# Hybrid network: convolutions, two attention stages and two mixture-of-experts feed-forward layers

A Trainium2 kernel in raw Bass, and a series of changes to it. Each change is traced through the code, then its result is given.

The kernel places one stream per engine, and semaphores order the streams: the sync engine loads weights and gate rows, the tensor engine multiplies into the eight banks of `ps`, and the scalar, vector and gpsimd engines evacuate, activate and scale. The two expert layers, `ffn2_pe` and `ffn3_pe`, walk `CHUNKS * EXP2` = 32 and `CHUNKS * EXP3` = 64 chunks of 512 tokens. For each chunk `hidden` fills `ps` banks, an activation and a gate product leave the result in one of eight `hid` buffers, and `output` adds it into bank 6 or 7. Counting semaphores such as `f2_act`, `f2_hid_ready` and `f2_out_chunk` say how many chunks each stage has finished. Gate values go out to DRAM and come back broadcast over all partitions into three `gate_rows` slots.

## The kernel

This version passes the check below. Parts that the changes do not touch are left out, as marked.

~~~python
from contextlib import ExitStack
import math
import numpy as np
import concourse.bass as bass
from concourse import mybir
F32 = mybir.dt.float32
F32R = mybir.dt.float32r
BF16 = mybir.dt.bfloat16
ALU = mybir.AluOpType
ACT = mybir.ActivationFunctionType
AX = mybir.AxisListType
P = 128
B, C, IMG = 8, 64, 16
N = IMG * IMG
G, J, U = 2, B // 2, N // P
TILES = B * U
TOK = B * N
IC = 32
POOLED = N // 4
HEADS = 8
EXP2, EXP3, HID = 8, 16, 128
CHUNK = 512
CHUNKS = TOK // CHUNK
CT = CHUNK // P
BLK = 32
NB = N // BLK
LEVELS = 3
THETA = 10000.0
PAD = IMG + 2
EPS_BN, EPS_LN, EPS_VAR, EPS_L2 = 1e-5, 1e-5, 1e-6, 1e-8
PAIRS = G * HEADS // 2
NEWTON = (J - 1) * PAIRS
HIDDEN_SCORE = -30000.0
VECS = ["bpg", "bt", "bw", "gamma", "beta", "b11", "b12", "b13", "b21", "b22", "b23",
        "g1", "be1", "m1", "v1", "g2", "be2", "m2", "v2", "a1", "a2"]
VI = {n: i for i, n in enumerate(VECS)}
CONSTS = [("ident", P), ("halfavg", P), ("cos", 256), ("sin", 256), ("lower", P), ("expand", U * P),
# ... lines 38 to 43 left out
NCONST = _at
# ... lines 45 to 53 left out
def constants():
    out = np.zeros((P, NCONST), np.float32)
    def put(name, a):
        at, w = CO[name]
        a = np.asarray(a, np.float32)
        out[:a.shape[0], at:at + w] = a.reshape(a.shape[0], w)
# ... lines 60 to 65 left out
    def rope(t):
        t = t.astype(np.float32).reshape(U, P, 1, half).repeat(4, axis=2)
        return t.transpose(1, 0, 2, 3)
# ... lines 69 to 84 left out
    def by_tile(a):
        return np.asarray(a, np.float32).reshape(U, P, -1).transpose(1, 0, 2)
    put("basis", by_tile(haar @ haar[::BLK].T))
    put("inblock", by_tile(np.tile(onehot, (1, U * B))))
# ... lines 89 to 99 left out
    put("newton", np.tile(np.stack([-f * f, 2 * f], axis=1).reshape(1, -1), (P, 1)))
    put("scale", by_tile(1.0 / np.sqrt(float(C)) / np.sqrt(tok + 1.0)))
    return out
def hybrid_kernel(nc, io, out):
    ctx = ExitStack()
    with ctx:
        def sb(name, shape, dt=F32):
            return ctx.enter_context(nc.sbuf_tensor(name, shape, dt))
        sems = {}
        def S(name):
            if name not in sems:
                sems[name] = ctx.enter_context(nc.semaphore(name))
            return sems[name]
        consts = sb("consts", [P, NCONST])
        vec = sb("vec", [P, len(VECS)])
        def con(name):
            at, w = CO[name]
            return consts[:, at:at + w]
        def v_(name):
            return vec[:, VI[name]:VI[name] + 1]
        ident = con("ident")
        x0 = sb("x0", [P, J * N])
        def over(at, name, shape, dt=F32):
            return nc.alloc_sbuf_tensor_at(name, shape, dt, offset=at)
        at_early = nc.sbuf_base
        early = sb("early", [P, 2 * EXP3 * 2 * HID])
        early_at = [0]
        def from_early(rows, words):
            at = early_at[0]
            early_at[0] += words
            return early[0:rows, at:at + words]
# ... lines 131 to 144 left out
        QK = theta_qk[:, :].rearrange("p (a t h c) -> p a t h c", a=2, t=TILES, h=2)
# ... lines 146 to 152 left out
        R = f_both[:, :].rearrange("p a t (h c) -> p (a t h c)", h=2).rearrange(
# ... lines 154 to 171 left out
        T = sb("T", [P, TILES, C])
# ... lines 173 to 175 left out
        XS = sb("XS", [P, TILES * P], F32R)
# ... lines 177 to 179 left out
        AH = sb("AH", [P, HEADS, 2, C], F32R)
        AL = sb("AL", [P, HEADS, 2, C], F32R)
        GH = sb("GH", [P, HEADS * C], F32R)
        GL = sb("GL", [P, HEADS * C], F32R)
# ... lines 184 to 186 left out
        KH, KL = (keys_gates[:, s * 4 * N:(s + 1) * 4 * N].rearrange("p (k h n) -> p k h n", k=2, h=2)
# ... lines 188 to 220 left out
        gates_row2 = nc.dram_tensor("gates_row2", [EXP2, TOK], F32, kind="Internal").ap()
        gates_row3 = nc.dram_tensor("gates_row3", [EXP3, TOK], F32, kind="Internal").ap()
# ... lines 223 to 225 left out
        gate_rows = [pT[:].rearrange("p k u n -> p (k u n)"), vproj[:].rearrange("p g u n -> p (g u n)"),
                     over(at_keys, "gate_row_keys", [P, TOK])[:]]
        hid_more = sb("hid_more", [P, 2, CHUNK])
        hid = [hid_al[:, 0, :], hid_al[:, 1, :], hid_g[:, 0, :], hid_g[:, 1, :],
# ... lines 230 to 255 left out
        ps = ctx.enter_context(nc.psum_tensor("ps", [P, 8, 512], F32))
        def banks(a, b):
            return ps[:, a:b, :].rearrange("p a n -> p (a n)")
        def upto(eng, name, j, a_round, more):
            if isinstance(j, int) and j * a_round + more <= 0:
                return
            eng.wait_ge(S(name), j * a_round + more)
        def gate_slot(which, e):
            so_far = sum(f % 3 == e % 3 for f in range(EXP2)) if which == 3 else 0
            return e % 3, so_far + e // 3 + 1
        def attention_steps(eng, step, in_loop=None):
# ... lines 267 to 277 left out
            def step(ins):
                done[0] += 1
                ins.then_inc(S(name), 1)
                eng.wait_ge(S(name), done[0])
            return step
        block = ctx.enter_context(nc.Block())
        def split_high(act, stack, bank, p, signal):
            for odd in range(2):
                h = slice(C * odd, C * odd + C)
                act.activation(tiles_of(stack, p, odd)[h], ps[h, bank, 0:2 * P].rearrange("p (t n) -> p t n", n=P),
                               ACT.Copy).then_inc(S(signal), 1)
        def split_low(dve, stack, bank, p, high, so_far, signal):
            for odd in range(2):
                h, o = slice(C * odd, C * odd + C), slice(C * (1 - odd), C * (1 - odd) + C)
                dve.wait_ge(S(high), so_far + 2 * p + odd + 1)
                ins = dve.tensor_tensor(tiles_of(stack, p, odd)[o], ps[h, bank, 0:2 * P].rearrange("p (t n) -> p t n", n=P),
                                        tiles_of(stack, p, odd)[h].bitcast(F32), ALU.subtract)
            ins.then_inc(S(signal), 1)
        def tiles_of(stack, p, odd):
            return stack[:, p * CHUNK:(p + 1) * CHUNK].rearrange("p (t o n) -> p t o n", o=2, n=P)[:, :, odd, :]
        @block.sync
        def _(sp):
            def load(dst, src, name):
                sp.dma_start(dst, src).then_inc(S(name), 16)
            load(w0[:], io["w0"], "l0_loaded")
            load(x0[:], io["x"], "l0_loaded")
            load(vec[:], io["vec"], "vec_loaded")
            load(wwT[:], io["wwT"], "ww_loaded")
            load(w3T[:], io["w3T"], "l1_loaded")
            load(w1T[:], io["w1T"], "l1_loaded")
            load(w3n[:], io["w3n"], "l1_loaded")
            load(w1n[:], io["w1n"], "l1_loaded")
            load(nsA[:], io["q3"][0:C, :], "ns_loaded")
            load(nsAT[:], io["q3T"], "ns_loaded")
            load(consts[:], io["consts"], "consts_loaded")
            load(wqT[:], io["wqT"], "attn_loaded")
            load(wkT[:], io["wkT"], "attn_loaded")
            load(wvT[:], io["wvT"], "attn_loaded")
            load(wu[:], io["wu"], "attn_loaded")
            load(bu[:], io["bu"], "attn_loaded")
            load(wq3[:], io["q3"], "l3_loaded")
            load(wv3[:], io["wv3"], "l3_loaded")
            load(wo3T[:], io["wo3T"], "l3_loaded")
            load(gw2[:], io["gw2"], "gate_loaded")
            load(gb2[:], io["gb2"], "gate_loaded")
            load(gw3[:], io["gw3"], "gate_loaded")
            load(gb3[:], io["gb3"], "gate_loaded")
            sp.wait_ge(S("b2_zeroed"), 1)
            for half in range(2):
                load(b2two[C * half:C * half + EXP2, :], io["b2"], "out_loaded")
            load(w2raw[:], io["f2_in"].rearrange("(e p) n -> p e n", p=P)[:, :, 0:HID], "w2_loaded")
            load(out2[:], io["f2_out"].rearrange("(e p) n -> p e n", p=P), "out_loaded")
            load(out3[:], io["f3_out"].rearrange("(e p) n -> p e n", p=P), "out_loaded")
            sp.wait_ge(S("folded"), 2)
            sp.wait_ge(S("wsign_ready"), 4)
            sp.wait_ge(S("f_shifted"), 2)
            sp.wait_ge(S("wy_ready"), 2)
            load(w3raw[:], io["f3_in"].rearrange("(e p) n -> p e n", p=P)[:, :, 0:2 * HID], "w3_loaded")
            for which, experts, rows in ((2, EXP2, gates_row2), (3, EXP3, gates_row3)):
                sp.wait_ge(S("gT_ready"), 2 * (which - 1))
                for o in range(2):
                    sp.dma_start(rows.rearrange("e (q o n) -> o e q n", o=2, n=P)[o],
                                 gT[C * o:C * o + experts]).then_inc(S("gates_stored"), 16)
                sp.wait_ge(S("gates_stored"), 32 * (which - 1))
                for e in range(experts):
                    slot, _ = gate_slot(which, e)
                    if e >= 3:
                        sp.wait_ge(S(f"f{which}_hid_ready"), CHUNKS * (e - 2))
                    for half in range(2):
                        at = slice(half * TOK // 2, (half + 1) * TOK // 2)
                        sp.dma_start(gate_rows[slot][:, at], rows[e:e + 1, at].broadcast_to([P, TOK // 2])).then_inc(
                            S(f"gate_row{slot}_{half}"), 16)
            for half in range(2):
                sp.wait_ge(S(("out_ready_act", "out_ready_vec")[half]), 1)
                s = slice(half * 512, (half + 1) * 512)
                sp.dma_start(out[:, s], yfin[:, s]).then_inc(S("stored"), 16)
            sp.wait_ge(S("stored"), 32)
        def split_weights(gp, hl, raw, experts, loaded, high, split):
            gp.wait_ge(S(loaded), 16)
            for k, e in enumerate(experts):
                gp.tensor_copy(hl[:, 0, e], raw[:, e]).then_inc(S(high), 1)
                gp.wait_ge(S(high), k + 1)
                gp.tensor_tensor(hl[:, 1, e], raw[:, e], hl[:, 0, e].bitcast(F32),
                                 ALU.subtract).then_inc(S(split), 1)
        def ln_pool(gp, n):
            gp.wait_ge(S("ln_mean"), n + 1)
            gp.tensor_tensor(xn[:, 8:16], T[:, 8:16], lnc[:, 1, 8:16].unsqueeze(2).broadcast_to([P, 8, C]),
                             ALU.subtract).then_inc(S("ln_centred"), 1)
        def projection_bank(q):
            return (q // 2 + 4) % 8
        def by_round(a, half):
            return a[:, half * 512:(half + 1) * 512].rearrange("p (j r) -> p j r", j=J // 2)
        def queries_keys(a, half):
            return QK[:, a, 8 * half:8 * half + 8].rearrange("p (j r) h c -> p j (r h c)", j=J // 2)
        def rotary(name):
            return con(name).unsqueeze(1).broadcast_to([P, J // 2, 256])
        def l3_pool(gp):
            gp.wait_ge(S("consts_loaded"), 16)
# ... lines 376 to 382 left out
            gp.tensor_tensor(m_d[:].rearrange("p (t c) -> p t c", c=C), V3[:],
                             pdia[:].unsqueeze(2).broadcast_to([P, TILES, C]),
                             ALU.mult).then_inc(S("diag_done"), 1)
        def attention_pool(gp):
            def scale_rows(j, n):
                upto(gp, "rowinv_ready", j, 2 * PAIRS, n + 1)
                gp.tensor_tensor(prob[:, n % 4], prob[:, n % 4],
                                 rowinv[:, n % 4, :].unsqueeze(2).broadcast_to([P, U, N]),
                                 ALU.mult).then_inc(S("p_scaled"), 1)
            def newton_z(j, s):
                gp.wait_ge(S("ns_factors"), j + 1)
                upto(gp, "nsy_ready", j, PAIRS, s + 1)
                gp.tensor_tensor(nsZ[:], ident[0:C, 0:C], nscoef[:, s, 1:2].broadcast_to([C, C]),
                                 ALU.mult).then_inc(S("nsz_ready"), 1)
            def step(j, k, there):
                if not isinstance(j, int):
                    newton_z(j, k - 2)
                if there(k + 1):
                    scale_rows(j, 2 * k + 2)
                    scale_rows(j, 2 * k + 3)
            gp.wait_ge(S("consts_loaded"), 16)
            attention_steps(gp, step)
        @block.gpsimd
        def _(gp):
            gp.memset(phi[:], 0.0).then_inc(S("blocks_zeroed"), 1)
            gp.memset(gw[:], 0.0).then_inc(S("blocks_zeroed"), 1)
            gp.memset(sgn[:], 0.0).then_inc(S("pads_zeroed"), 1)
            gp.memset(w3s[:], 0.0).then_inc(S("pads_zeroed"), 1)
            gp.memset(w1s[:], 0.0).then_inc(S("pads_zeroed"), 1)
            gp.memset(zeros[:], 0.0).then_inc(S("zeros_ready"), 1)
            gp.wait_ge(S("zeros_ready"), 1)
            gp.memset(ones64[:], 1.0).then_inc(S("ones_ready"), 1)
            gp.memset(b2two[:], 0.0).then_inc(S("b2_zeroed"), 1)
            gp.memset(gates[:], 0.0).then_inc(S("gates_zeroed"), 1)
            gp.wait_ge(S("attn_loaded"), 80)
            split_weights(gp, w2hl, w2raw, [slice(0, EXP2)], "w2_loaded", "w2_high", "w2_split")
            ln_pool(gp, 0)
            gp.wait_ge(S("ln_normalised"), 4)
            for u in range(2):
                t8 = T[:, 8 * u:8 * u + 8, :]
                gp.tensor_tensor(t8, t8, bu[:].unsqueeze(1).broadcast_to([P, 8, C]),
                                 ALU.add).then_inc(S("t_biased"), 1)
            attention_pool(gp)
            ln_pool(gp, 1)
            split_weights(gp, w3hl, w3raw, [slice(e, e + 4) for e in range(0, EXP3, 4)], "w3_loaded", "w3_high", "w3_split")
            ln_pool(gp, 2)
            l3_pool(gp)
            ln_pool(gp, 3)
            for kk in range(CHUNKS * EXP3):
                e, c = kk // CHUNKS, kk % CHUNKS
                slot, filled = gate_slot(3, e)
                gp.wait_ge(S(f"gate_row{slot}_{c // 2}"), 16 * filled)
                gp.wait_ge(S("f3_glu"), kk + 1)
                gp.tensor_tensor(hid[kk % 8], hid[kk % 8], gate_rows[slot][:, c * CHUNK:(c + 1) * CHUNK],
                                 ALU.mult).then_inc(S("f3_hid_ready"), 1)
        def stream_half(b):
            return T[:, 8 * b:8 * b + 8, :].rearrange("p (h i) c -> p i h c", h=2)
        def turned_half(b):
            return ps[:, b, :].rearrange("p (i h c) -> p i h c", i=4, h=2)
        def ln_act(act, n, table_after=None):
            act.wait_ge(S("ln_var"), n + 1)
            act.activation(lnc[:, 6, :], lnc[:, 5, :], ACT.Sqrt).then_inc(S("ln_std"), 1)
            if table_after:
                act.preload_act_table(table_after)
# ... lines 447 to 449 left out
        def gate_act(act, n, first_chunks):
            experts = (EXP2, EXP3)[n]
            act.wait_ge(S("gate_shifted"), n + 1)
            act.activation(gexp[:, :, 0:experts], logit[:, :, 0:experts],
                           ACT.Exp).then_inc(S("gate_exp"), 1)
            act.preload_act_table((ACT.Gelu, ACT.Silu)[n])
            first_chunks()
            for b in range(2):
                act.wait_ge(S("gates_transposed"), 2 * n + b + 1)
                act.activation(gT[:, 4 * b:4 * b + 4].rearrange("p q n -> p (q n)"), ps[:, 4 + b, :],
                               ACT.Copy).then_inc(S("gT_ready"), 1)
        def transposed_copy(eng, j, n):
# ... lines 462 to 470 left out
            def key_high(j, k):
                upto(act, "k_projected", j, PAIRS, k + 1)
                upto(act, "scores_ready", j, 2 * PAIRS, 2 * k - 2)
                act.activation(KH[:, k % 2].rearrange("p h n -> p (h n)"), ps[:, 0, :],
                               ACT.Copy).then_inc(S("kh_ready"), 1)
# ... lines 476 to 482 left out
            def value_copy(j, m, u):
                upto(act, "v_projected", j, G * U, U * m + u + 1)
                upto(act, "pv_done", j, PAIRS, PAIRS + 4 * m - 4)
                act.activation(vproj[:, m % 2, u, :], ps[:, 7, :], ACT.Copy).then_inc(S("v_ready"), 1)
            def out_copy(j, m):
                upto(act, "pv_done", j, PAIRS, PAIRS + 4 * m + 4)
                upto(act, "out_turned", j, G, G + m)
                act.activation(outT[:], ps[:, 5, 0:N], ACT.Copy).then_inc(S("outT_ready"), 1)
# ... lines 491 to 507 left out
        def _(act):
# ... lines 509 to 515 left out
            for g in range(G):
                h = slice(C * g, C * g + C)
                act.activation(w3s[h, :, h], w3T[h], ACT.Sign).then_inc(S("wsign_ready"), 1)
                act.activation(w1s[h, h], w1T[h], ACT.Sign).then_inc(S("wsign_ready"), 1)
# ... lines 520 to 542 left out
            def positive(p, so_far):
                s = slice(p * 512, (p + 1) * 512)
                act.wait_ge(S("prelu_in"), so_far + p + 1)
                act.activation(vb[:, s], va[:, s], ACT.Relu).then_inc(S("positive_ready"), 1)
# ... lines 547 to 561 left out
            def gelu(kk):
                e = kk // CHUNKS
                act.wait_ge(S("f2_h_ready"), kk + 1)
                if kk >= 8:
                    act.wait_ge(S("f2_out_chunk"), kk - 7)
                act.activation(hid[kk % 8], ps[:, kk % 4, :], ACT.Gelu,
                               bias=out2[:, e, C:C + 1]).then_inc(S("f2_act"), 1)
            def silu(kk):
                act.wait_ge(S("f3_h_ready"), kk + 1)
                if kk >= 2:
                    act.wait_ge(S("f3_glu"), kk - 1)
                act.activation(act_out[:, kk % 2, :], ps[:, 2 * (kk % 3), :],
                               ACT.Silu).then_inc(S("f3_act"), 1)
            act.wait_ge(S("out_loaded"), 64)
            gate_act(act, 0, lambda: [gelu(kk) for kk in range(4)])
            for kk in range(4, CHUNKS * EXP2):
                gelu(kk)
            act.wait_ge(S("f2_out_chunk"), CHUNKS * EXP2 - 2)
            act.activation(sums[:, 0, :], ps[:, 6, :], ACT.Copy).then_inc(S("f2_sum_act"), 1)
            act.wait_ge(S("f2_turned"), 1)
            act.activation(stream_half(0), turned_half(0), ACT.Copy).then_inc(S("T_act"), 2)
            ln_act(act, 2)
            for q in range(0, TILES, 2):
                act.wait_ge(S("qkv_ready"), q // 2 + 1)
                z = ps[:, projection_bank(q), 0:384].rearrange("p (g c) -> p g c", g=2)
                act.activation(QK[:, :, q:q + 2].rearrange("p a t h c -> p t a (h c)"),
# ... lines 588 to 609 left out
            gate_act(act, 1, lambda: [silu(kk) for kk in range(2)])
            for kk in range(2, CHUNKS * EXP3):
                silu(kk)
            act.wait_ge(S("f3_out_chunk"), CHUNKS * EXP3 - 2)
            act.activation(yfin[:, 0:512], ps[:, 6, :], ACT.Copy).then_inc(S("out_ready_act"), 1)
        def keep_clock(pe, bank, products):
            for _ in range(products):
                pe.matmul(ps[:, bank, :], w3s[:, 0, :], sgn2[:, 0:512], start=True, stop=True)
        def ln_pe(pe, n):
            for p in range(4):
# ... lines 620 to 625 left out
        def gate_pe(pe, n):
            experts, weight = ((EXP2, gw2), (EXP3, gw3))[n]
            pe.wait_ge(S("gate_loaded"), 64)
            for q in range(TILES):
                if q % 4 == 0:
                    pe.wait_ge(S("ln_low"), 4 * (2 * n + 1) + q // 4 + 1)
                for h in range(2):
                    tokens = slice(q * P + h * C, q * P + (h + 1) * C)
                    mm = pe.matmul(ps[h * C:(h + 1) * C, 4 + q // 8, (q % 8) * experts:(q % 8 + 1) * experts],
                                   XS[:, tokens].bitcast(F32), weight[:], start=True, stop=True)
                if q % 8 == 7:
                    mm.then_inc(S("gate_logits"), 1)
        def gates_pe(pe, n):
            pe.wait_ge(S("gates_ready"), n + 1)
            for p in range(4):
                for t in range(2):
                    q = CT * p + 2 * t
                    mm = pe.transpose(ps[:, 4 + p // 2, (p % 2) * 2 * P + t * P:(p % 2) * 2 * P + (t + 1) * P],
                                      gates[:, q:q + 2].rearrange("p t c -> p (t c)"), ident)
                if p % 2 == 1:
                    mm.then_inc(S("gates_transposed"), 1)
        def attention_pe(pe):
            def keys(j, k):
# ... lines 649 to 651 left out
                for h in range(2):
                    o = ps[:, 0, h * N:(h + 1) * N]
                    head = 2 * (k % 4) + h
                    pe.matmul(o, AH[:, head].rearrange("p d c -> p (d c)"), xcur[:, g, :], start=True, stop=False)
                    mm = pe.matmul(o, AL[:, head].rearrange("p d c -> p (d c)"), xcur[:, g, :],
                                   start=False, stop=True)
                mm.then_inc(S("k_projected"), 1)
            def value(j, m, u):
# ... lines 660 to 664 left out
                pe.matmul(ps[:, 7, :], x, GH[:], start=True, stop=False)
                pe.matmul(ps[:, 7, :], x, GL[:], start=False, stop=True).then_inc(S("v_projected"), 1)
            def scores(j, n):
                g, k = (n // 8) % 2, n // 2
# ... lines 669 to 683 left out
            def products(j, k):
# ... lines 685 to 690 left out
                for su in range(U):
                    for h in range(2):
                        head = 2 * (k % 4) + h
                        mm = pe.matmul(ps[h * C:(h + 1) * C, 5, 0:N], vproj[:, g, su, head * C:(head + 1) * C],
                                       pT[:, (2 * k + h) % 4, su, :], start=(k % 4 == 0 and su == 0),
                                       stop=(k % 4 == 3 and su == 1), skip_group_check=True)
                mm.then_inc(S("pv_done"), 1)
            def turn_out(j, m, there):
# ... lines 699 to 704 left out
            def newton_a():
                pe.matmul(ps[0:C, 6, 0:C], nsAT[:], nsX[:, 1, :], start=True,
                          stop=True).then_inc(S("ns_ax"), 1)
            def newton_b():
                pe.matmul(ps[0:C, 6, 2 * C:3 * C], nsX[:, 0, :], nsY[:], start=True, stop=True)
                pe.matmul(ps[0:C, 6, C:2 * C], nsY[:], nsX[:, 0, :], start=True,
                          stop=True).then_inc(S("ns_xy"), 1)
# ... lines 712 to 744 left out
        def start_sums(pe):
            for q in range(TILES):
                c, t = q // CT, q % CT
                pe.matmul(ps[C * (c % 2):C * (c % 2) + C, 6 + c // 2, t * P:(t + 1) * P], T[:, q, :], ident,
                          start=(t == 0), stop=False, skip_group_check=True)
        def sums_of(c):
            return slice(C * (c % 2), C * (c % 2) + C), 6 + c // 2
        def ffn2_pe(pe):
            def hidden(kk):
                e, c = kk // CHUNKS, kk % CHUNKS
                if kk >= 4:
                    pe.wait_ge(S("f2_act"), kk - 3)
                for s in range(2):
                    mm = pe.matmul(ps[:, kk % 4, :], w2hl[:, s, e], XS[:, c * CHUNK:(c + 1) * CHUNK],
                                   start=(s == 0), stop=(s == 1))
                mm.then_inc(S("f2_h_ready"), 1)
            def output(kk):
                e, c = kk // CHUNKS, kk % CHUNKS
                half, bank = sums_of(c)
                pe.wait_ge(S("f2_hid_ready"), kk + 1)
                pe.matmul(ps[half, bank, :], out2[:, e, 0:C], hid[kk % 8], start=False,
                          stop=False, skip_group_check=True).then_inc(S("f2_out_chunk"), 1)
            pe.wait_ge(S("w2_split"), 1)
            for kk in range(4):
                hidden(kk)
            gates_pe(pe, 0)
            for kk in range(4, 6):
                hidden(kk)
            pe.wait_ge(S("out_loaded"), 64)
            pe.wait_ge(S("gT_ready"), 2)
            for o in range(2):
                if o == 1:
                    pe.wait_ge(S("b2_even_done"), 1)
                h = slice(C * o, C * o + C)
                for c in range(CHUNKS):
                    half, bank = sums_of(c)
                    mm = pe.matmul(ps[half, bank, :].rearrange("p (t o n) -> p t o n", o=2, n=P)[:, :, o, :],
                                   b2two[h, :], gT[h, 2 * c:2 * c + 2, :], start=False, stop=False,
                                   skip_group_check=True)
                if o == 0:
                    mm.then_inc(S("b2_even_done"), 1)
            pe.wait_ge(S("out_loaded"), 64)
            for k in range(0, CHUNKS * EXP2, 2):
                for kk in (k, k + 1):
                    output(kk)
                for kk in (k + 6, k + 7):
                    if kk < CHUNKS * EXP2:
                        hidden(kk)
        def ffn3_pe(pe):
            def hidden(kk):
                e, c = kk // CHUNKS, kk % CHUNKS
                if kk >= 3:
                    pe.wait_ge(S("f3_glu"), kk - 2)
                for w in range(2):
                    for s in range(2):
                        mm = pe.matmul(ps[:, 2 * (kk % 3) + w, :], w3hl[:, s, e, w * HID:(w + 1) * HID],
                                       XS[:, c * CHUNK:(c + 1) * CHUNK], start=(s == 0), stop=(s == 1))
                mm.then_inc(S("f3_h_ready"), 1)
            def output(kk):
                e, c = kk // CHUNKS, kk % CHUNKS
                half, bank = sums_of(c)
                pe.wait_ge(S("f3_hid_ready"), kk + 1)
                pe.matmul(ps[half, bank, :], out3[:, e, :], hid[kk % 8], start=False,
                          stop=False, skip_group_check=True).then_inc(S("f3_out_chunk"), 1)
            pe.wait_ge(S("w3_split"), EXP3 // 4)
            for kk in range(2):
                hidden(kk)
            gates_pe(pe, 1)
            pe.wait_ge(S("gT_ready"), 4)
            for kk in range(2, 6):
                hidden(kk)
            pe.wait_ge(S("out_loaded"), 64)
            for k in range(0, CHUNKS * EXP3, 2):
                for kk in (k, k + 1):
                    output(kk)
                for kk in (k + 6, k + 7):
                    if kk < CHUNKS * EXP3:
                        hidden(kk)
        def l3_pe(pe):
            pe.wait_ge(S("qkvw_ready"), 6)
            for q in range(TILES):
                if q % CT == 0:
                    pe.wait_ge(S("ln_low"), 8 + q // CT + 1)
                for part in range(2):
                    mm = pe.matmul(ps[:, projection_bank(q), (q % 2) * 192:(q % 2 + 1) * 192], XS[:, q * P:(q + 1) * P],
                                   qkvw[:, part, :], start=(part == 0), stop=(part == 1))
                if q % 2 == 1:
                    mm.then_inc(S("qkv_ready"), 1)
            pass
            pe.wait_ge(S("v3_ready"), 8)
            for u in range(U):
                mm = pe.matmul(ps[:, 3, :], con("inblock")[:, u * P:(u + 1) * P],
                               V3[:].rearrange("p (j u g) c -> p j u (g c)", j=J, u=U)[:, :, u, :],
                               start=(u == 0), stop=(u == 1))
            mm.then_inc(S("vsum_ready"), 1)
            for p in range(2):
                pe.matmul(ps[:, 6 + p, :], con("lower"), V3[:, 8 * p:8 * p + 8, :].rearrange("p t c -> p (t c)"),
                          start=True, stop=True).then_inc(S("prefix_ready"), 1)
            pe.wait_ge(S("rotated"), 4)
            pe.wait_ge(S("basis_ready"), 2)
            for j in range(J):
                for g in range(G):
                    b = 2 * j + g
                    for u in range(U):
                        t = 4 * j + 2 * u + g
                        for h in range(2):
                            mm = pe.matmul(ps[h * C:(h + 1) * C, 0, b * NB:(b + 1) * NB],
                                           R[:, t, h].rearrange("p a c -> p (a c)"), basis2[:, t, h],
                                           start=(u == 0), stop=(u == 1))
            mm.then_inc(S("qk8_ready"), 1)
            pe.wait_ge(S("qk8_evac"), 2)
            for b in range(B):
                mm = pe.matmul(ps[0:NB, 1, b * NB:(b + 1) * NB], q8[:, b, :], k8[:, b, :],
                               start=True, stop=True)
            mm.then_inc(S("F8_ready"), 1)
            pe.wait_ge(S("F8_evac"), 1)
            for u in range(U):
                mm = pe.matmul(ps[:, 2, u * 64:(u + 1) * 64], con("expand")[0:NB, u * P:(u + 1) * P],
                               F8[:], start=True, stop=True)
            mm.then_inc(S("far_ready"), 1)
            pass
            pe.wait_ge(S("p8_ready"), 1)
            pe.transpose(ps[:, 4, 0:P], p8[:].rearrange("p u b n -> p (u b n)"), ident).then_inc(S("p8T_ready"), 1)
            pe.wait_ge(S("p8T_evac"), 1)
            pe.wait_ge(S("vsum_evac"), 1)
            for u in range(U):
                h = slice(C * u, C * u + C)
                mm = pe.matmul(ps[:, u, :], p8T[h, :], vsum[h].rearrange("p b c -> p (b c)"), start=True, stop=True)
            mm.then_inc(S("yfar_ready"), 1)
            pass
        @block.tensor
        def _(pe):
# ... lines 877 to 882 left out
            for j in range(J):
                pe.wait_ge(S("theta_ready"), j // 2 + 1)
                for u in range(U):
                    at = (j % 2) * N + u * P
                    mm = pe.matmul(ps[:, 5 + j // 2, at:at + P], theta[:, j * N + u * P:j * N + (u + 1) * P],
                                   phi[:, j].rearrange("p g m -> p (g m)"), start=True, stop=True)
                if j % 2 == 1:
                    mm.then_inc(S("f_ready"), 1)
            pe.wait_ge(S("pg_ready"), 1)
            pe.wait_ge(S("ww_loaded"), 16)
            for j in range(J):
                mm = pe.matmul(ps[:, 4, j * P:(j + 1) * P], pg[:, j].rearrange("p d m -> p (d m)"), wwT[:],
                               start=True, stop=True)
            mm.then_inc(S("gw_done"), 1)
            pe.wait_ge(S("attn_loaded"), 80)
            for h in range(HEADS):
                mm = pe.matmul(ps[:, 7, h * C:(h + 1) * C], wkT[:, h, :], wqT[:, h, :],
                               start=True, stop=True)
            mm.then_inc(S("folded"), 1)
            pe.wait_ge(S("consts_loaded"), 16)
            for p in range(2):
                pe.wait_ge(S("f_prob_ready"), p + 1)
                for t in range(CT):
                    q = 8 * p + 2 * t
                    mm = pe.transpose(ps[:, p, t * P:(t + 1) * P],
                                      f_prob[:, q:q + 2, :].rearrange("p g m -> p (g m)"), ident)
                mm.then_inc(S("f_transposed"), 1)
# ... lines 910 to 975 left out
        def l3_vector(dve, step, tt, ts, stt):
            def cosines(half):
                tt(by_round(m_a, half), queries_keys(0, half), rotary("cos"), ALU.mult)
                step(tt(by_round(m_d, half), queries_keys(1, half), rotary("cos"), ALU.mult))
            def norms(half):
                dve.wait_ge(S("squared"), 4 * half + 4)
                dve.tensor_reduce(n2[:, 0, TILES * half:TILES * (half + 1)],
                                  squares[:, :, 8 * half:8 * half + 8].rearrange("p a t h c -> p (t h) a c"), AX.XY,
                                  ALU.add).then_inc(S("n2_ready"), 1)
# ... lines 985 to 1008 left out
            for u in range(U):
                dst = basis2[:].rearrange("p (j u g) h n -> p j u (g h) n", j=J, u=U)[:, :, u]
                tt(dst, con("basis")[:, u * NB:(u + 1) * NB].unsqueeze(1).unsqueeze(1).broadcast_to([P, J, 2 * G, NB]),
                   inv[:, :, u].unsqueeze(3).broadcast_to([P, J, 2 * G, NB]), ALU.mult).then_inc(S("basis_ready"), 1)
            dve.wait_ge(S("vsum_ready"), 1)
            tt(vsum[:], ps[:, 3, :].rearrange("p (b c) -> p b c", c=C),
               con("sameb").unsqueeze(2).broadcast_to([P, B, C]), ALU.mult).then_inc(S("vsum_evac"), 1)
            dve.wait_ge(S("rotated"), 4)
            step(tt(m_a[:].rearrange("p (t c) -> p t c", c=C), R[:, :, 0].rearrange("p t a c -> p t (a c)"),
# ... lines 1018 to 1022 left out
            def table(name):
                return con(name).rearrange("p (u n) -> p u n", u=U).unsqueeze(2).broadcast_to([P, U, B, 9])
            def of_u(a, u):
                return a.rearrange("p (j u g) -> p j u g", j=J, u=U)[:, :, u, :]
# ... lines 1027 to 1033 left out
            def over(c):
                return c.unsqueeze(3).broadcast_to([P, U, B, 9])
# ... lines 1036 to 1053 left out
            def blocks(name):
                return con(name).rearrange("p (u n) -> p u n", u=U).unsqueeze(2).broadcast_to([P, U, B, NB])
# ... lines 1056 to 1079 left out
        def _(dve):
            step = step_of(dve, "dve_step")
            tt, ts, stt = dve.tensor_tensor, dve.tensor_scalar, dve.scalar_tensor_tensor
            def wide(c, n=C, t=TILES):
                return c.unsqueeze(2).broadcast_to([P, t, n])
# ... lines 1085 to 1165 left out
            def half_of(a, p):
                return a[:, p * 512:(p + 1) * 512]
            def norm_and_prelu(p, bank, ready, k, dst, a, after, done):
                v = half_of(va, p)
                dve.wait_ge(S(ready), p + 1)
                stt(v, ps[:, bank + p, :], col[:, 34 + k:35 + k], v, ALU.mult, ALU.add).then_inc(S("prelu_in"), 1)
                dve.wait_ge(S("prelu_in"), 2 * k + p + 1)
                step(ts(half_of(dst, p), v, 0.0, v_(a), ALU.min, ALU.mult))
# ... lines 1174 to 1192 left out
            def query_or_key(part, h):
                return qkvw[:, part, 0:P].rearrange("p (a h c) -> p a h c", a=2, h=2)[:, :, h, :]
# ... lines 1195 to 1250 left out
            def tokens(j, m):
                upto(dve, "scores_ready", j, 2 * PAIRS, 8 * m - 8)
                dve.wait_ge(S("ln_low"), 1 if isinstance(j, int) else 4)
                src = XS[:].bitcast(F32).rearrange("p (j u g n) -> p j u g n", j=J, u=U, g=G)
                at = j + m // 2
                at = slice(at, at + 1) if isinstance(at, int) else bass.ds(at, 1)
                dve.tensor_copy(xcur[:, m % 2, :].rearrange("p (u n) -> p u n", u=U).unsqueeze(1),
                                src[:, at, :, m % 2, :]).then_inc(S("xcur_ready"), 1)
            layer_norm(0, after_first=lambda: tokens(0, 0))
            def key_low(j, k):
                upto(dve, "kh_ready", j, PAIRS, k + 1)
                tt(KL[:, k % 2].rearrange("p h n -> p (h n)"), ps[:, 0, :],
                   KH[:, k % 2].rearrange("p h n -> p (h n)").bitcast(F32),
                   ALU.subtract).then_inc(S("kl_ready"), 1)
# ... lines 1265 to 1270 left out
            def invert_sums(j, n):
                upto(dve, "probs_ready", j, 2 * PAIRS, n + 1)
                dve.reciprocal(rowinv[:, n % 4, :], rowsum[:, n % 4, :]).then_inc(S("rowinv_ready"), 1)
            def add_out(j, m):
                dve.wait_ge(S("t_biased"), 2)
                upto(dve, "out_turned", j, G, G + m + 1)
                at = slice(j, j + 1) if isinstance(j, int) else bass.ds(j, 1)
                t = T[:].rearrange("p (j u g) c -> p j u g c", j=J, u=U)[:, at, :, m % 2, :]
                tt(t, t, ps[:, 7, 0:U * C].rearrange("p (u c) -> p u c", u=U).unsqueeze(1),
                   ALU.add).then_inc(S("stream_added"), 1)
# ... lines 1281 to 1285 left out
            def newton_y(j, s):
                upto(dve, "nsz_ready", j, PAIRS, s + 1)
                upto(dve, "ns_ax", j, PAIRS, s + 1)
                stt(nsY[:], ps[0:C, 6, 0:C], nscoef[:, s, 0:1], nsZ[:], ALU.mult, ALU.add).then_inc(S("nsy_ready"), 1)
            def newton_x(j, s):
                upto(dve, "ns_xy", j, PAIRS, s + 1)
                dve.tensor_copy(nsX[:].rearrange("p a c -> p (a c)"),
                                ps[0:C, 6, C:3 * C]).then_inc(S("nsx_ready"), 1)
# ... lines 1294 to 1315 left out
            dve.sem_inc(S("nsy_ready"), 1)
            attention_steps(dve, attention_step, in_loop=newton_factors)
            dve.wait_ge(S("pinv_done"), 1)
            raw = ps[:, 6, 0:C].rearrange("p (a c) -> p a c", a=2)
            step(dve.tensor_copy(query_or_key(0, 1), raw))
            tt(query_or_key(1, 1), raw, query_or_key(0, 1).bitcast(F32), ALU.subtract).then_inc(S("qkvw_ready"), 2)
            dve.wait_ge(S("stream_added"), G + G * J)
            layer_norm(1)
            gate(0)
            for kk in range(CHUNKS * EXP2):
                e, c = kk // CHUNKS, kk % CHUNKS
                slot, filled = gate_slot(2, e)
                dve.wait_ge(S(f"gate_row{slot}_{c // 2}"), 16 * filled)
                dve.wait_ge(S("f2_act"), kk + 1)
                tt(hid[kk % 8], hid[kk % 8], gate_rows[slot][:, c * CHUNK:(c + 1) * CHUNK],
                   ALU.mult).then_inc(S("f2_hid_ready"), 1)
            dve.wait_ge(S("f2_out_chunk"), CHUNKS * EXP2)
            dve.tensor_copy(sums[:, 1, :], ps[:, 7, :]).then_inc(S("f2_sum_vec"), 1)
            dve.wait_ge(S("f2_turned"), 2)
            step(dve.tensor_copy(stream_half(1), turned_half(1)))
            dve.wait_ge(S("T_act"), 2)
            layer_norm(2)
            l3_vector(dve, step, tt, ts, stt)
            layer_norm(3)
            gate(1)
            for kk in range(CHUNKS * EXP3):
                dve.wait_ge(S("f3_act"), kk + 1)
                if kk >= 8:
                    dve.wait_ge(S("f3_out_chunk"), kk - 7)
                tt(hid[kk % 8], ps[:, 2 * (kk % 3) + 1, :], act_out[:, kk % 2, :], ALU.mult).then_inc(S("f3_glu"), 1)
            dve.wait_ge(S("f3_out_chunk"), CHUNKS * EXP3)
            dve.tensor_copy(yfin[:, 512:1024], ps[:, 7, :]).then_inc(S("out_ready_vec"), 1)
def kernel(**inputs):
# ... lines 1349 to 1351 left out
    def twice(m):
        return np.concatenate([m, m], axis=0)
    def rows(v):
        return np.broadcast_to(v[None, :], (P, v.shape[0]))
    vec = {"bw": a["L0_conv_bw"], "gamma": a["L0_conv_gamma"], "beta": a["L0_conv_beta"]}
    vec.update({n: a["L1_conv_" + n] for n in VECS if n not in vec and n not in ("bpg", "bt")})
# ... lines 1358 to 1361 left out
    def blocks(m):
        z = np.zeros_like(m)
        return np.block([[m, z], [z, m]])
    no_weight = np.zeros((C, IC), np.float32)
    def by_head(w, dup):
        t = w.reshape(C, HEADS, C).transpose(2, 1, 0)
        return np.concatenate([t, t], axis=2) if dup else t
    def twice_in(w):
        return np.concatenate([w, w], axis=1)
    def picks(experts):
        e, p = np.arange(experts)[:, None, None], np.arange(P)[None, :, None]
        return (p % C == e).astype(np.float32)
    def expert_rows(*parts):
        w = np.concatenate(parts, axis=2)
        return w.reshape(w.shape[0] * P, -1)
    w3, w1 = a["L1_conv_w3"], a["L1_conv_w1"]
    arrays = {
# ... lines 1379 to 1386 left out
        "w1n": twice(w1.reshape(C, C)),
        "wqT": by_head(a["L2_attn_Wq"], False),
        "wkT": by_head(a["L2_attn_Wk"], True),
        "wvT": by_head(a["L2_attn_Wv"], True),
        "wu": a["L2_attn_Wu"].reshape(HEADS, C, C).transpose(1, 0, 2),
        "bu": rows(a["L2_attn_bu"]),
        "q3": twice(a["L3_attn_W_Q"]),
        "q3T": a["L3_attn_W_Q"].T,
        "wv3": np.concatenate([a["L3_attn_W_V"]] * 2, axis=1),
        "wo3T": a["L3_attn_W_O"].T,
        "gw2": twice(a["L2_ffn_gate_w"]),
        "gb2": rows(a["L2_ffn_gate_b"]),
        "gw3": twice(a["L3_ffn_gate_w"]),
        "gb3": rows(a["L3_ffn_gate_b"]),
        "f2_in": expert_rows(twice_in(a["L2_ffn_W1"]), picks(EXP2)),
        "f2_out": expert_rows(a["L2_ffn_W2"], a["L2_ffn_b1"][:, :, None]),
        "b2": a["L2_ffn_b2"],
        "f3_in": expert_rows(twice_in(a["L3_ffn_w1"]), twice_in(a["L3_ffn_w2"]), picks(EXP3)),
        "f3_out": expert_rows(a["L3_ffn_w3"]),
        "consts": constants(),
    }
    arrays = {k: np.ascontiguousarray(v) for k, v in arrays.items()}
    nc = bacc.Bacc("TRN2", target_bir_lowering=False, num_devices=1)
    io = {k: nc.dram_tensor(f"in_{k}", v.shape, mybir.dt.from_np(v.dtype), kind="ExternalInput").ap()
          for k, v in arrays.items()}
    out = nc.dram_tensor("out_y", (P, J * N), F32, kind="ExternalOutput").ap()
# ... lines 1413 to 1418 left out
~~~

## The check

Each version is built for the chip and then run in the instruction-level simulator with its race detector on. The run must end, and the outputs must be finite and agree with the reference within bounds. A version can fail by a data race (a PSUM bank conflict among them), a semaphore race, a deadlock, NaN or inf, wrong values, a read of memory that it has not written, or a refusal by the build. The simulator fills memory that was never written with NaN and refuses most reads of bytes that still belong to an earlier tile.

## Change 1, to the kernel above

~~~diff
--- before.py
+++ after.py
@@ -314,7 +314,7 @@
             load(wkT[:], io["wkT"], "attn_loaded")
             load(wvT[:], io["wvT"], "attn_loaded")
             load(wu[:], io["wu"], "attn_loaded")
-            load(bu[:], io["bu"], "attn_loaded")
+            load(bu[:], io["bu"], "bu_loaded")
             load(wq3[:], io["q3"], "l3_loaded")
             load(wv3[:], io["wv3"], "l3_loaded")
             load(wo3T[:], io["wo3T"], "l3_loaded")
@@ -768,7 +768,7 @@
             for kk in range(4):
                 hidden(kk)
             gates_pe(pe, 0)
-            for kk in range(4, 6):
+            for kk in range(4, 8):
                 hidden(kk)
             pe.wait_ge(S("out_loaded"), 64)
             pe.wait_ge(S("gT_ready"), 2)
@@ -784,10 +784,10 @@
                 if o == 0:
                     mm.then_inc(S("b2_even_done"), 1)
             pe.wait_ge(S("out_loaded"), 64)
-            for k in range(0, CHUNKS * EXP2, 2):
-                for kk in (k, k + 1):
+            for k in range(0, CHUNKS * EXP2, 4):
+                for kk in range(k, k + 4):
                     output(kk)
-                for kk in (k + 6, k + 7):
+                for kk in range(k + 8, k + 12):
                     if kk < CHUNKS * EXP2:
                         hidden(kk)
         def ffn3_pe(pe):
@@ -811,13 +811,13 @@
                 hidden(kk)
             gates_pe(pe, 1)
             pe.wait_ge(S("gT_ready"), 4)
-            for kk in range(2, 6):
+            for kk in range(2, 8):
                 hidden(kk)
             pe.wait_ge(S("out_loaded"), 64)
-            for k in range(0, CHUNKS * EXP3, 2):
-                for kk in (k, k + 1):
+            for k in range(0, CHUNKS * EXP3, 4):
+                for kk in range(k, k + 4):
                     output(kk)
-                for kk in (k + 6, k + 7):
+                for kk in range(k + 8, k + 12):
                     if kk < CHUNKS * EXP3:
                         hidden(kk)
         def l3_pe(pe):
~~~

The load of `bu` now signals `bu_loaded` instead of `attn_loaded`, and `ffn2_pe` and `ffn3_pe` issue `hidden` eight chunks ahead and work in groups of four. Two things are to be checked: whether the waits on `f2_act`, `f3_glu`, `f2_out_chunk` and `f3_out_chunk` can all be met in the new order, and whether the loads signalling `attn_loaded` and `bu_loaded` add up to the counts waited for.

In `ffn2_pe`, `hidden(4)` to `hidden(7)` wait for `f2_act` 1 to 4, which `gelu(0)` to `gelu(3)` supply without an `f2_out_chunk` wait. `gelu(8)` needs one output, and `output(0)` is issued before `hidden(8)`. In `ffn3_pe`, `hidden(7)` waits for `f3_glu` 5, and the vector engine waits on `f3_out_chunk` only from chunk 8. `hidden(11)` needs `f3_glu` 9, whose product needs one output, already issued. These waits can be met.

The sync block puts `wqT`, `wkT`, `wvT` and `wu` on `attn_loaded`, 16 each, 64 in all; the 16 of `bu` go to `bu_loaded`. Two waits still ask for more: `pe.wait_ge(S("attn_loaded"), 80)` and `gp.wait_ge(S("attn_loaded"), 80)`.

Once all four loads have landed the count stays at 64. The tensor engine halts before the `wkT` and `wqT` matmuls, so their `folded` increment never comes, and gpsimd halts before `split_weights`. Nothing queued behind either wait can run, and engines that need those results stop too: a deadlock.

Verdict: it deadlocks.

Result: the version deadlocked.

~~~text
DeadlockException: Deadlock detected!
simulate(): machine quiescent with 55 timeline(s) still parked — deadlock:
  core 0 I-1380: parked on DeviceAcquire { device: Engine { engine: PE, component: WAIT_STAGE }, role: OTHER, parts: DeviceParts { mask: 65535, mode: 0 } }
  core 0 I-1380: parked on SemWait { wait: SyncWait { sync_type: semaphore, id: 106, ant_name: Some("attn_loaded"), wait_mode: sem_ge_imm, wait_value: Some(80), wait_reg: None }, receive_overhead_ns: 29 }
  core 0 I-1381: parked on DeviceAcquire { device: Engine { engine: PE, component: WAIT_STAGE }, role: OTHER, parts: DeviceParts { mask: 65535, mode: 0 } }
  core 0 I-1382: parked on DeviceAcquire { device: Engine { engine: PE, component: WAIT_STAGE }, role: OTHER, parts: DeviceParts { mask: 65535, mode: 0 } }
[cut]
~~~

## Change 2, to the kernel above

~~~diff
--- before.py
+++ after.py
@@ -314,7 +314,7 @@
             load(wkT[:], io["wkT"], "attn_loaded")
             load(wvT[:], io["wvT"], "attn_loaded")
             load(wu[:], io["wu"], "attn_loaded")
-            load(bu[:], io["bu"], "attn_loaded")
+            load(bu[:], io["bu"], "bu_loaded")
             load(wq3[:], io["q3"], "l3_loaded")
             load(wv3[:], io["wv3"], "l3_loaded")
             load(wo3T[:], io["wo3T"], "l3_loaded")
@@ -324,10 +324,10 @@
             load(gb3[:], io["gb3"], "gate_loaded")
             sp.wait_ge(S("b2_zeroed"), 1)
             for half in range(2):
-                load(b2two[C * half:C * half + EXP2, :], io["b2"], "out_loaded")
+                load(b2two[C * half:C * half + EXP2, :], io["b2"], "b2_loaded")
             load(w2raw[:], io["f2_in"].rearrange("(e p) n -> p e n", p=P)[:, :, 0:HID], "w2_loaded")
-            load(out2[:], io["f2_out"].rearrange("(e p) n -> p e n", p=P), "out_loaded")
-            load(out3[:], io["f3_out"].rearrange("(e p) n -> p e n", p=P), "out_loaded")
+            load(out2[:], io["f2_out"].rearrange("(e p) n -> p e n", p=P), "out2_loaded")
+            load(out3[:], io["f3_out"].rearrange("(e p) n -> p e n", p=P), "out3_loaded")
             sp.wait_ge(S("folded"), 2)
             sp.wait_ge(S("wsign_ready"), 4)
             sp.wait_ge(S("f_shifted"), 2)
@@ -343,10 +343,8 @@
                     slot, _ = gate_slot(which, e)
                     if e >= 3:
                         sp.wait_ge(S(f"f{which}_hid_ready"), CHUNKS * (e - 2))
-                    for half in range(2):
-                        at = slice(half * TOK // 2, (half + 1) * TOK // 2)
-                        sp.dma_start(gate_rows[slot][:, at], rows[e:e + 1, at].broadcast_to([P, TOK // 2])).then_inc(
-                            S(f"gate_row{slot}_{half}"), 16)
+                    sp.dma_start(gate_rows[slot], rows[e:e + 1, :].broadcast_to([P, TOK])).then_inc(
+                        S(f"gate_row{slot}"), 16)
             for half in range(2):
                 sp.wait_ge(S(("out_ready_act", "out_ready_vec")[half]), 1)
                 s = slice(half * 512, (half + 1) * 512)
@@ -414,7 +412,7 @@
             gp.memset(ones64[:], 1.0).then_inc(S("ones_ready"), 1)
             gp.memset(b2two[:], 0.0).then_inc(S("b2_zeroed"), 1)
             gp.memset(gates[:], 0.0).then_inc(S("gates_zeroed"), 1)
-            gp.wait_ge(S("attn_loaded"), 80)
+            gp.wait_ge(S("bu_loaded"), 16)
             split_weights(gp, w2hl, w2raw, [slice(0, EXP2)], "w2_loaded", "w2_high", "w2_split")
             ln_pool(gp, 0)
             gp.wait_ge(S("ln_normalised"), 4)
@@ -431,7 +429,7 @@
             for kk in range(CHUNKS * EXP3):
                 e, c = kk // CHUNKS, kk % CHUNKS
                 slot, filled = gate_slot(3, e)
-                gp.wait_ge(S(f"gate_row{slot}_{c // 2}"), 16 * filled)
+                gp.wait_ge(S(f"gate_row{slot}"), 16 * filled)
                 gp.wait_ge(S("f3_glu"), kk + 1)
                 gp.tensor_tensor(hid[kk % 8], hid[kk % 8], gate_rows[slot][:, c * CHUNK:(c + 1) * CHUNK],
                                  ALU.mult).then_inc(S("f3_hid_ready"), 1)
@@ -572,7 +570,7 @@
                     act.wait_ge(S("f3_glu"), kk - 1)
                 act.activation(act_out[:, kk % 2, :], ps[:, 2 * (kk % 3), :],
                                ACT.Silu).then_inc(S("f3_act"), 1)
-            act.wait_ge(S("out_loaded"), 64)
+            act.wait_ge(S("out2_loaded"), 16)
             gate_act(act, 0, lambda: [gelu(kk) for kk in range(4)])
             for kk in range(4, CHUNKS * EXP2):
                 gelu(kk)
@@ -770,20 +768,15 @@
             gates_pe(pe, 0)
             for kk in range(4, 6):
                 hidden(kk)
-            pe.wait_ge(S("out_loaded"), 64)
+            pe.wait_ge(S("b2_loaded"), 32)
             pe.wait_ge(S("gT_ready"), 2)
-            for o in range(2):
-                if o == 1:
-                    pe.wait_ge(S("b2_even_done"), 1)
-                h = slice(C * o, C * o + C)
-                for c in range(CHUNKS):
-                    half, bank = sums_of(c)
-                    mm = pe.matmul(ps[half, bank, :].rearrange("p (t o n) -> p t o n", o=2, n=P)[:, :, o, :],
-                                   b2two[h, :], gT[h, 2 * c:2 * c + 2, :], start=False, stop=False,
-                                   skip_group_check=True)
-                if o == 0:
-                    mm.then_inc(S("b2_even_done"), 1)
-            pe.wait_ge(S("out_loaded"), 64)
+            for c in range(CHUNKS):
+                half, bank = sums_of(c)
+                for o in range(2):
+                    h = slice(C * o, C * o + C)
+                    pe.matmul(ps[half, bank, :].rearrange("p (t o n) -> p t o n", o=2, n=P)[:, :, o, :],
+                              b2two[h, :], gT[h, 2 * c:2 * c + 2, :], start=False, stop=False, skip_group_check=True)
+            pe.wait_ge(S("out2_loaded"), 16)
             for k in range(0, CHUNKS * EXP2, 2):
                 for kk in (k, k + 1):
                     output(kk)
@@ -813,7 +806,7 @@
             pe.wait_ge(S("gT_ready"), 4)
             for kk in range(2, 6):
                 hidden(kk)
-            pe.wait_ge(S("out_loaded"), 64)
+            pe.wait_ge(S("out3_loaded"), 16)
             for k in range(0, CHUNKS * EXP3, 2):
                 for kk in (k, k + 1):
                     output(kk)
@@ -894,7 +887,7 @@
                 mm = pe.matmul(ps[:, 4, j * P:(j + 1) * P], pg[:, j].rearrange("p d m -> p (d m)"), wwT[:],
                                start=True, stop=True)
             mm.then_inc(S("gw_done"), 1)
-            pe.wait_ge(S("attn_loaded"), 80)
+            pe.wait_ge(S("attn_loaded"), 64)
             for h in range(HEADS):
                 mm = pe.matmul(ps[:, 7, h * C:(h + 1) * C], wkT[:, h, :], wqT[:, h, :],
                                start=True, stop=True)
@@ -1325,7 +1318,7 @@
             for kk in range(CHUNKS * EXP2):
                 e, c = kk // CHUNKS, kk % CHUNKS
                 slot, filled = gate_slot(2, e)
-                dve.wait_ge(S(f"gate_row{slot}_{c // 2}"), 16 * filled)
+                dve.wait_ge(S(f"gate_row{slot}"), 16 * filled)
                 dve.wait_ge(S("f2_act"), kk + 1)
                 tt(hid[kk % 8], hid[kk % 8], gate_rows[slot][:, c * CHUNK:(c + 1) * CHUNK],
                    ALU.mult).then_inc(S("f2_hid_ready"), 1)
~~~

The change splits `out_loaded` and `attn_loaded` into narrower semaphores, loads each gate row in one DMA, and interleaves the even and odd `b2two` matmuls without `b2_even_done`. Two things are to be checked: whether every wait on a split semaphore covers the loads its reader needs, and whether the `b2two` matmuls for `o` 0 and 1 of one `ps` bank are kept from writing it together.

Two `b2two` loads put 32 on `b2_loaded`, and the bias matmuls wait for 32. `out2` and `out3` each have one load and a wait for 16 before their `output` loops, and the scalar engine waits for `out2_loaded` before its `gelu` bias reads it. `bu_loaded` gets 16 for a wait of 16, and `attn_loaded` four loads for a wait of 64. Each of these waits takes the full sum of its loads.

For `c` = 0, `sums_of` gives partitions 0 to 63 of bank 6 for both values of `o`. The stationary operand `b2two[h, :]` starts at partition 0 for `o` = 0 and at 64 for `o` = 1, so the two matmuls occupy different row tiles of the array. They stand next to each other with no wait between. The `t o n` view gives them disjoint columns, but the same bank and quadrants.

The Trainium skill's page "PSUM — Partial Sum Buffer" says different row tiles cannot access one bank at the same time, and software must keep them apart. Issue order does not, because row tiles run concurrently. The first pair already collides on `ps`.

Verdict: it fails with a data race.

Result: the version failed with a data race.

~~~text
PsumBankConflict: PSUM bank conflict (core 0): PE WRITE(ps) and the earlier PE WRITE(ps) both use PSUM bank 6, partitions 0-31, and nothing orders them: the earlier instruction is PE instruction #1050 and engine PE is only synchronized with PE instructions through #1045. PSUM collision: two Tensor Engine matmuls from different row tiles (stationary operands at SBUF partitions 0 and 64, tiling mode 64x64) write the same PSUM bank quadrant (partitions 0-63 and 0-63) without ordering. The PE array runs different row tiles of one tiling mode concurrently; on trn2 this is NRT error 1004 (PSUM_COLLISION) at 4 or more fp32 columns per matmul and silently wrong sums at 1-2 columns. Order the two with a semaphore wait, or put them on different banks. (neuron-cc's scheduler fences such pairs, in a pass concourse does not run; Tile serializes the accesses to each PSUM bank.)
[cut]
~~~

## Change 3, to the kernel above

~~~diff
--- before.py
+++ after.py
@@ -784,10 +784,10 @@
                 if o == 0:
                     mm.then_inc(S("b2_even_done"), 1)
             pe.wait_ge(S("out_loaded"), 64)
-            for k in range(0, CHUNKS * EXP2, 2):
-                for kk in (k, k + 1):
+            for k in range(0, CHUNKS * EXP2, 4):
+                for kk in range(k, k + 4):
                     output(kk)
-                for kk in (k + 6, k + 7):
+                for kk in range(k + 8, k + 12):
                     if kk < CHUNKS * EXP2:
                         hidden(kk)
         def ffn3_pe(pe):
@@ -811,13 +811,13 @@
                 hidden(kk)
             gates_pe(pe, 1)
             pe.wait_ge(S("gT_ready"), 4)
-            for kk in range(2, 6):
+            for kk in range(2, 8):
                 hidden(kk)
             pe.wait_ge(S("out_loaded"), 64)
-            for k in range(0, CHUNKS * EXP3, 2):
-                for kk in (k, k + 1):
+            for k in range(0, CHUNKS * EXP3, 4):
+                for kk in range(k, k + 4):
                     output(kk)
-                for kk in (k + 6, k + 7):
+                for kk in range(k + 8, k + 12):
                     if kk < CHUNKS * EXP3:
                         hidden(kk)
         def l3_pe(pe):
~~~

The main loops of `ffn2_pe` and `ffn3_pe` now take four chunks per pass with `hidden` issued from `k + 8`, and the opening range in `ffn3_pe` runs to 8. Two things are to be checked: whether the `f3_glu` waits in `hidden` can be met before the first `output`, and whether `ffn2_pe` issues `hidden` for every `kk` before the matching `output`.

In `ffn3_pe`, `hidden(kk)` waits for `f3_glu` at `kk - 2`, so `hidden(7)` asks for 5. `silu(4)` and the product for chunk 4 need `hidden(4)` and earlier products, no `output`: the vector engine first waits on `f3_out_chunk` at chunk 8. All six calls of `range(2, 8)` can proceed.

In `ffn2_pe` the opening calls are still `range(4)` and `range(4, 6)`, chunks 0 to 5, while the loop issues chunks 8 to 31. Chunks 6 and 7 are never computed, so `f2_h_ready` can reach only 6 + 24 = 30. `gelu(6)` passes its wait for 7 on the increment of `hidden(8)` and reads bank 2, which holds chunk 2. That is a second fault, wrong values, but outputs are compared only if the run ends.

The shifted counts keep the layer moving up to `output(29)`. Then `output(30)` waits for `f2_hid_ready` 31, the vector engine for `f2_act` 31, and `gelu(30)` for `f2_h_ready` 31. Only `hidden` in `ffn2_pe` raises that last one, and none is left: the circle is closed.

Verdict: it deadlocks.

Result: the version deadlocked.

~~~text
DeadlockException: Deadlock detected!
simulate(): machine quiescent with 42 timeline(s) still parked — deadlock:
  core 0 I-1079: parked on SemWait { wait: SyncWait { sync_type: semaphore, id: 189, ant_name: Some("f2_h_ready"), wait_mode: sem_ge_imm, wait_value: Some(31), wait_reg: None }, receive_overhead_ns: 4 }
  core 0 I-118: parked on SemWait { wait: SyncWait { sync_type: semaphore, id: 117, ant_name: Some("gT_ready"), wait_mode: sem_ge_imm, wait_value: Some(4), wait_reg: None }, receive_overhead_ns: 0 }
  core 0 I-2469: parked on DeviceAcquire { device: Engine { engine: PE, component: WAIT_STAGE }, role: OTHER, parts: DeviceParts { mask: 65535, mode: 0 } }
[cut]
~~~

## Change 4, to the kernel above

~~~diff
--- before.py
+++ after.py
@@ -314,7 +314,7 @@
             load(wkT[:], io["wkT"], "attn_loaded")
             load(wvT[:], io["wvT"], "attn_loaded")
             load(wu[:], io["wu"], "attn_loaded")
-            load(bu[:], io["bu"], "attn_loaded")
+            load(bu[:], io["bu"], "bu_loaded")
             load(wq3[:], io["q3"], "l3_loaded")
             load(wv3[:], io["wv3"], "l3_loaded")
             load(wo3T[:], io["wo3T"], "l3_loaded")
@@ -324,10 +324,10 @@
             load(gb3[:], io["gb3"], "gate_loaded")
             sp.wait_ge(S("b2_zeroed"), 1)
             for half in range(2):
-                load(b2two[C * half:C * half + EXP2, :], io["b2"], "out_loaded")
+                load(b2two[C * half:C * half + EXP2, :], io["b2"], "b2_loaded")
             load(w2raw[:], io["f2_in"].rearrange("(e p) n -> p e n", p=P)[:, :, 0:HID], "w2_loaded")
-            load(out2[:], io["f2_out"].rearrange("(e p) n -> p e n", p=P), "out_loaded")
-            load(out3[:], io["f3_out"].rearrange("(e p) n -> p e n", p=P), "out_loaded")
+            load(out2[:], io["f2_out"].rearrange("(e p) n -> p e n", p=P), "out2_loaded")
+            load(out3[:], io["f3_out"].rearrange("(e p) n -> p e n", p=P), "out3_loaded")
             sp.wait_ge(S("folded"), 2)
             sp.wait_ge(S("wsign_ready"), 4)
             sp.wait_ge(S("f_shifted"), 2)
@@ -343,10 +343,8 @@
                     slot, _ = gate_slot(which, e)
                     if e >= 3:
                         sp.wait_ge(S(f"f{which}_hid_ready"), CHUNKS * (e - 2))
-                    for half in range(2):
-                        at = slice(half * TOK // 2, (half + 1) * TOK // 2)
-                        sp.dma_start(gate_rows[slot][:, at], rows[e:e + 1, at].broadcast_to([P, TOK // 2])).then_inc(
-                            S(f"gate_row{slot}_{half}"), 16)
+                    sp.dma_start(gate_rows[slot], rows[e:e + 1, :].broadcast_to([P, TOK])).then_inc(
+                        S(f"gate_row{slot}"), 16)
             for half in range(2):
                 sp.wait_ge(S(("out_ready_act", "out_ready_vec")[half]), 1)
                 s = slice(half * 512, (half + 1) * 512)
@@ -414,7 +412,7 @@
             gp.memset(ones64[:], 1.0).then_inc(S("ones_ready"), 1)
             gp.memset(b2two[:], 0.0).then_inc(S("b2_zeroed"), 1)
             gp.memset(gates[:], 0.0).then_inc(S("gates_zeroed"), 1)
-            gp.wait_ge(S("attn_loaded"), 80)
+            gp.wait_ge(S("bu_loaded"), 16)
             split_weights(gp, w2hl, w2raw, [slice(0, EXP2)], "w2_loaded", "w2_high", "w2_split")
             ln_pool(gp, 0)
             gp.wait_ge(S("ln_normalised"), 4)
@@ -431,7 +429,7 @@
             for kk in range(CHUNKS * EXP3):
                 e, c = kk // CHUNKS, kk % CHUNKS
                 slot, filled = gate_slot(3, e)
-                gp.wait_ge(S(f"gate_row{slot}_{c // 2}"), 16 * filled)
+                gp.wait_ge(S(f"gate_row{slot}"), 16 * filled)
                 gp.wait_ge(S("f3_glu"), kk + 1)
                 gp.tensor_tensor(hid[kk % 8], hid[kk % 8], gate_rows[slot][:, c * CHUNK:(c + 1) * CHUNK],
                                  ALU.mult).then_inc(S("f3_hid_ready"), 1)
@@ -572,7 +570,7 @@
                     act.wait_ge(S("f3_glu"), kk - 1)
                 act.activation(act_out[:, kk % 2, :], ps[:, 2 * (kk % 3), :],
                                ACT.Silu).then_inc(S("f3_act"), 1)
-            act.wait_ge(S("out_loaded"), 64)
+            act.wait_ge(S("out2_loaded"), 16)
             gate_act(act, 0, lambda: [gelu(kk) for kk in range(4)])
             for kk in range(4, CHUNKS * EXP2):
                 gelu(kk)
@@ -770,7 +768,7 @@
             gates_pe(pe, 0)
             for kk in range(4, 6):
                 hidden(kk)
-            pe.wait_ge(S("out_loaded"), 64)
+            pe.wait_ge(S("b2_loaded"), 32)
             pe.wait_ge(S("gT_ready"), 2)
             for o in range(2):
                 if o == 1:
@@ -783,7 +781,7 @@
                                    skip_group_check=True)
                 if o == 0:
                     mm.then_inc(S("b2_even_done"), 1)
-            pe.wait_ge(S("out_loaded"), 64)
+            pe.wait_ge(S("out2_loaded"), 16)
             for k in range(0, CHUNKS * EXP2, 2):
                 for kk in (k, k + 1):
                     output(kk)
@@ -813,7 +811,7 @@
             pe.wait_ge(S("gT_ready"), 4)
             for kk in range(2, 6):
                 hidden(kk)
-            pe.wait_ge(S("out_loaded"), 64)
+            pe.wait_ge(S("out3_loaded"), 16)
             for k in range(0, CHUNKS * EXP3, 2):
                 for kk in (k, k + 1):
                     output(kk)
@@ -894,7 +892,7 @@
                 mm = pe.matmul(ps[:, 4, j * P:(j + 1) * P], pg[:, j].rearrange("p d m -> p (d m)"), wwT[:],
                                start=True, stop=True)
             mm.then_inc(S("gw_done"), 1)
-            pe.wait_ge(S("attn_loaded"), 80)
+            pe.wait_ge(S("attn_loaded"), 64)
             for h in range(HEADS):
                 mm = pe.matmul(ps[:, 7, h * C:(h + 1) * C], wkT[:, h, :], wqT[:, h, :],
                                start=True, stop=True)
@@ -1325,7 +1323,7 @@
             for kk in range(CHUNKS * EXP2):
                 e, c = kk // CHUNKS, kk % CHUNKS
                 slot, filled = gate_slot(2, e)
-                dve.wait_ge(S(f"gate_row{slot}_{c // 2}"), 16 * filled)
+                dve.wait_ge(S(f"gate_row{slot}"), 16 * filled)
                 dve.wait_ge(S("f2_act"), kk + 1)
                 tt(hid[kk % 8], hid[kk % 8], gate_rows[slot][:, c * CHUNK:(c + 1) * CHUNK],
                    ALU.mult).then_inc(S("f2_hid_ready"), 1)
~~~

The change gives `bu`, `b2two`, `out2` and `out3` their own load semaphores, and fills each gate row with one DMA signalling `gate_row{slot}` in place of two halves. Two things are to be checked: whether each wait's count matches the loads that signal its semaphore and covers what its reader uses, and whether `16 * filled` on `gate_row{slot}` means that the expert's whole row has landed.

Four loads put 64 on `attn_loaded`, and the tensor engine waits for 64 before reading `wkT` and `wqT`. `bu` alone raises `bu_loaded` to the 16 gpsimd waits for ahead of its `t_biased` adds. Two `b2two` loads make the 32 awaited on `b2_loaded`. `out2_loaded` 16 precedes both the `gelu` bias reads and `output` in `ffn2_pe`, and `out3_loaded` 16 precedes `output` in `ffn3_pe`. Each wait takes the whole sum of its loads, so no other load can stand in.

One DMA adds 16 to `gate_row{slot}`. In `gate_slot`, experts 0, 3 and 6 are fills 1, 2 and 3 of slot 0; the second layer starts slots 0 and 1 at fill 4 and slot 2 at 3. A refill for expert `e` waits for `CHUNKS * (e - 2)` products; the last four, those of expert `e - 3`, read the slot's earlier fill and stand behind the wait on it.

The second layer's first fills follow `gT_ready` 4, raised after the scalar engine saw `f2_out_chunk` 30, hence after chunk 28 of expert 7 had its row. Two fills of one slot never overlap, so `16 * filled` means the full row.

Verdict: it passes the check.

Result: the version passed the check.

## Change 5, on top of change 4

~~~diff
--- before.py
+++ after.py
@@ -314,7 +314,7 @@
             load(wkT[:], io["wkT"], "attn_loaded")
             load(wvT[:], io["wvT"], "attn_loaded")
             load(wu[:], io["wu"], "attn_loaded")
-            load(bu[:], io["bu"], "bu_loaded")
+            load(bu[:], io["bu"], "attn_loaded")
             load(wq3[:], io["q3"], "l3_loaded")
             load(wv3[:], io["wv3"], "l3_loaded")
             load(wo3T[:], io["wo3T"], "l3_loaded")
~~~

The load of `bu` signals `attn_loaded` again instead of `bu_loaded`, and nothing else changes. Two things are to be checked: whether the wait for 64 on `attn_loaded` before the `wkT` and `wqT` matmuls means that both have landed, and whether the wait for 16 on `bu_loaded` in the `gpsimd` block has a load that signals it.

The sync block now puts five loads on `attn_loaded`, in the order `wqT`, `wkT`, `wvT`, `wu`, `bu`, 16 each, 80 in all. No wait separates them. The tensor engine still has `pe.wait_ge(S("attn_loaded"), 64)` ahead of the matmuls on `wkT[:, h, :]` and `wqT[:, h, :]`.

The Trainium skill's page "DMA: Bandwidth & Descriptors" states that completion is not first-in, first-out per issuing engine. The first four loads make 64, but so do `wkT`, `wvT`, `wu` and `bu`, with nothing from `wqT`. The wait can pass while `wqT` is still on its way, and the fold would then multiply bytes not yet loaded. The count does not say which loads have landed: a semaphore race on `attn_loaded`, real on a chip as well.

The printed sync block has no load left that names `bu_loaded`, while `gp.wait_ge(S("bu_loaded"), 16)` remains, so gpsimd would stand there for good. That second fault shows only when no engine can move any further; the ambiguous count is met earlier, when the tensor engine takes its wait for 64.

Verdict: it fails with a semaphore race.

Result: the version failed with a semaphore race.

~~~text
SemaphoreRace: PE (I-1356) waits for semaphore $106 attn_loaded >= 64, which can be met by SP (I-69) (incremented it to 16), SP (I-70) (incremented it to 32), SP (I-71) (incremented it to 48), SP (I-72) (incremented it to 64) and also by SP (I-70) (incremented it to 32), SP (I-71) (incremented it to 48), SP (I-72) (incremented it to 64), SP (I-73) (incremented it to 80): on hardware the wait may pass after either.
~~~

## Change 6, to the kernel above

~~~diff
--- before.py
+++ after.py
@@ -768,7 +768,7 @@
             for kk in range(4):
                 hidden(kk)
             gates_pe(pe, 0)
-            for kk in range(4, 6):
+            for kk in range(4, 8):
                 hidden(kk)
             pe.wait_ge(S("out_loaded"), 64)
             pe.wait_ge(S("gT_ready"), 2)
@@ -784,10 +784,10 @@
                 if o == 0:
                     mm.then_inc(S("b2_even_done"), 1)
             pe.wait_ge(S("out_loaded"), 64)
-            for k in range(0, CHUNKS * EXP2, 2):
-                for kk in (k, k + 1):
+            for k in range(0, CHUNKS * EXP2, 4):
+                for kk in range(k, k + 4):
                     output(kk)
-                for kk in (k + 6, k + 7):
+                for kk in range(k + 8, k + 12):
                     if kk < CHUNKS * EXP2:
                         hidden(kk)
         def ffn3_pe(pe):
~~~

In `ffn2_pe`, `hidden` is issued for eight chunks before the first `output`, and the main loop then alternates four `output` calls with four `hidden` calls. Two things are to be checked: whether the `f2_act` and `f2_out_chunk` waits can all be met without a cycle, and whether each `ps` bank and `hid[kk % 8]` buffer is free before chunk `kk` overwrites it.

`hidden(4)` to `hidden(7)` wait for `f2_act` 1 to 4. `gelu(0)` to `gelu(3)` give these before the scalar engine waits on `gates_transposed`, and `gates_pe(pe, 0)` is queued ahead of `hidden(4)`. In the pass at `k`, `output(k + 3)` needs `gelu(k + 3)`, whose `hidden` is already issued and which asks for `f2_out_chunk` `k - 4`. `hidden(k + 11)` asks for `f2_act` `k + 8`; `gelu(k + 7)` needs its issued `hidden` and `f2_out_chunk` `k`, reached in the previous pass. Passes 0 to 20 issue chunks 8 to 31, so all 32 exist, and every wait looks back to work already queued.

Chunk `kk` uses bank `kk % 4`, and `hidden(kk)` waits for `f2_act` `kk - 3`: `gelu(kk - 4)`, the bank's reader, has finished. `gelu(kk)` overwrites `hid[kk % 8]` after `f2_out_chunk` `kk - 7`. The Trainium skill's page "TensorE: Matmul & The Clock Gate" says matmuls end in program order, so that count means `output(kk - 8)` is done with the buffer. `f2_act` and `f2_hid_ready` order the gate product between writer and reader.

Verdict: it passes the check.

Result: the version passed the check.
